# A change to a kernel

A Trainium2 kernel in raw Bass. Each change is traced through the code before it is run; then its result is given, and at the end why.

## The inputs

From the reference program:

~~~python
kernel_name = 'mk_adj_preln_d4_adj_r2_2b8be6'
~~~

The reference program's inputs, by name, type and shape:

~~~text
x: float32 [4096, 128]
adj: float32 [4096, 4096]
L0_gnn_gat_W: float32 [3, 128, 128]
L0_gnn_gat_a: float32 [3, 256, 1]
L0_gnn_edge_Wih: float32 [384, 128]
L0_gnn_edge_Whh: float32 [384, 128]
L0_gnn_edge_bih: float32 [384]
L0_gnn_edge_bhh: float32 [384]
L0_gnn_node_Wih: float32 [384, 128]
L0_gnn_node_Whh: float32 [384, 128]
L0_gnn_node_bih: float32 [384]
L0_gnn_node_bhh: float32 [384]
L1_gnn_weight: float32 [128, 128]
L1_gnn_bias: float32 [128]
L2_gnn_W: float32 [128, 128]
L2_gnn_attn_src: float32 [1, 128]
L2_gnn_attn_dst: float32 [1, 128]
L3_gnn_evals: float32 [4096]
L3_gnn_t: float32 [1]
~~~

## The kernel

This version passes the check below. Parts that the changes do not touch are left out, as marked.

~~~python
from contextlib import ExitStack, nullcontext
import concourse.bass as bass
from concourse import mybir
F32 = mybir.dt.float32
BF16 = mybir.dt.bfloat16
I32 = mybir.dt.int32
ALU = mybir.AluOpType
ACT = mybir.ActivationFunctionType
AX = mybir.AxisListType
P = 128
N = 4096
C = 128
T = N // P
CH = 512
Q = N // CH
B = CH // P
G = T // B
SLOT = B * CH
# ... lines 19 to 24 stand in the diff
STEEP = 2.0 ** 126
NEAR_UNIT = 2.0 ** -64
TINY = 1e-15
MAXNORM = 1.0 - 1e-5
CLIP = 1.0 - 2.0 ** -23
# ... lines 30 to 33 left out
class Chain:
    def __init__(self, engine, sem):
        self.engine, self.sem, self.at, self.n = engine, sem, 0, 0
    def __call__(self, instruction):
        self.n += 1
        instruction.then_inc(self.sem, 1)
        self.engine.wait_ge(self.sem, self.at + self.n)
    def also(self, instruction):
        self.n += 1
        instruction.then_inc(self.sem, 1)
    def enter(self, i, per):
        self.kept, self.per = self.at + self.n, per
        self.at, self.n = i * per + self.kept, 0
    def leave(self, times):
        assert self.n == self.per, (self.n, self.per)
        self.at, self.n = self.kept + times * self.per, 0
class Count:
    def __init__(self):
        self.at, self.n = 0, 0
# ... lines 53 to 56 left out
        self.kept, self.per = self.at + self.n, per
        self.at, self.n = i * per + self.kept, 0
    def leave(self, times):
        assert self.n == self.per, (self.n, self.per)
        self.at, self.n = self.kept + times * self.per, 0
def s_flat(s, i):
# ... lines 63 to 70 stand in the diff
            return ctx.enter_context(nc.sbuf_tensor(name, shape, dt))
        def sem(name):
            return ctx.enter_context(nc.semaphore(name))
        banks = [ctx.enter_context(nc.psum_tensor(f"bank{i}", [P, CH], F32)) for i in range(8)]
        arena = sb("arena", [P, 189 * 256])
        def at(kb, *dims, dt=F32):
            n = 1
            for d in dims:
                n *= d
            words = n if dt == F32 else n // 2
            start = int(kb * 256)
            v = arena[:, start:start + words]
            if dt != F32:
                v = v.bitcast(dt)
            if len(dims) == 1:
                return v
            names = "abcd"[:len(dims)]
            return v.rearrange(f"p ({' '.join(names)}) -> p {' '.join(names)}", **dict(zip(names, dims)))
        ring = [at(8 * s, SLOT) for s in range(G)]
        ring_all = at(0, G * SLOT)
        groups = [r.rearrange("p (b i) -> p b i", b=B) for r in ring]
        X = at(64, T, C)
        R = 80
# ... lines 94 to 100 left out
        sums = at(R + 72, N)
# ... lines 102 to 108 left out
        e_bc = at(R + 32, 2 * HEADS, HALF)
        no_edge, not_positive_edge = (at(R + 80 + 4 * i, HALF, dt=BF16) for i in range(2))
        signed_e = at(R + 88, HALF)
        logits = [at(R + 16, HALF), at(R + 24, HALF), at(R + 96, HALF)]
# ... lines 113 to 117 left out
        supT, attT = at(R + 32, N), at(R + 48, N)
# ... lines 119 to 123 left out
        TMP = at(R + 48, T, C)
        ACC = at(R + 64, T, C)
        chunk = at(R + 80, CH)
        src_bc = at(R + 16, N)
        M2 = at(R, T, C)
        acc4, tmp4, h4 = (at(R + 48 + 2 * i, B, C) for i in range(3))
        hT4 = at(R + 54, CH)
# ... lines 131 to 139 stand in the diff
        wx = [sb(f"wih{i}", [P, 3 * C]) for i in range(2)]
        wh = [sb(f"whh{i}", [P, 3 * C]) for i in range(2)]
        ga = sb("ga", [P, 2 * HEADS])
        U = sb("U", [P, 2 * HEADS])
        bi = sb("bi", [P, 2, 3])
# ... lines 145 to 161 left out
        ones = sb("ones", [P, 1])
        sup_d = nc.dram_tensor("sup_d", (P, CH + N), F32, kind="Internal").ap()
        attT_d = nc.dram_tensor("attT_d", (P, CH + N), F32, kind="Internal").ap()
        hT_d = nc.dram_tensor("hT_d", (P, N), F32, kind="Internal").ap()
        e_d = nc.dram_tensor("e_d", (2 * HEADS, N), F32, kind="Internal").ap()
        nm_d = nc.dram_tensor("nm_d", (HEADS * T, P), F32, kind="Internal").ap()
        gat_d = nc.dram_tensor("gat_d", (3 * T, P), F32, kind="Internal").ap()
        names = """const_loaded edges_sloped src_second_broadcast hw_turned hw_turn_copied sums_copied
            support_group_ready first_dst_loaded first_loaded second_broadcast x_added gru_scaled ln_factors
            squares_ready dve_chain signed_chain plain_chain edges_scaled blocks_cleared edge_cols_copied
            ln_var ln_sd h_ready tiles_turned turn_copied u_ready v_ready v_copied v19_ready masks_ready
            support_copied support_stored edges_summed edges_ready edges_stored edge_cols_turned flag_ready
            e_broadcast logits_ready logits_used row_max_final den_scaled den_ready nm_turned nm_rows_ready
            nm_stored nm_used hw_ready hw_copied probs_ready probs_free heads_ready exponents_ready att_copied
# ... lines 176 to 187 stand in the diff
        freed = [sem(f"tile_freed{i}") for i in range(G)]
# ... lines 189 to 195 stand in the diff
        def settle(engine, name):
            engine.sem_inc(S[name], 1)
        block = ctx.enter_context(nc.Block())
        @block.sync
        def _(sp):
            def load(p, i, g, src):
                sp.wait_ge(freed[g], i + (used[p] + 1))
                dst = ring[g] if p == PASS_GATMAX else groups[g]
                sp.dma_start(dst, src).then_inc(loaded[g], 16)
            for k in range(4):
                sp.dma_start(X[:, G * k:G * k + G, :], x_v[:, G * k:G * k + G, :]).then_inc(x_loaded[k], 16)
            for dst, src in ((ident[:], ident_in), (gwT, gatWT), (ga[:], gata), (not_i[:], notI_in)):
# ... lines 208 to 214 stand in the diff
                        with sp.Fori(0, 4) as i:
                            for g in range(G):
                                n = used[p] + half * 8 + g // 4 + 1
                                for slot, dst, src in (
                                        (g % 4, ring[g % 4], natural[:, bass.ds(i * G + g, 1), half * HALF:(half + 1) * HALF]
                                         .rearrange("p r j -> p (r j)")),
                                        (4 + g % 4, groups[4 + g % 4], v[:, B * g:B * g + B, bass.ds(i * CH + half * 4 * CH, CH)])):
                                    sp.wait_ge(freed[slot], i * 2 + n)
                                    sp.dma_start(dst, src).then_inc(loaded[slot], 16)
                elif p == PASS_GATMAX:
                    for half in range(2):
                        with sp.Fori(0, 4) as i:
                            for g in range(G):
# ... lines 228 to 236 stand in the diff
        def _(pool):
            pool.memset(ones[:], 1.0).then_inc(S["ones_ready"], 1)
            for name, n in (("logits_used", 3), ("probs_free", 4)):
                for _ in range(n):
# ... lines 241 to 256 left out
            any_negative = pool.value_load(flag_i[NEG0:NEG0 + 1, 0:1], min_val=0, max_val=N)
            def broadcast(first_row, half, place, signal):
                for h in range(HEADS):
                    pool.dma_start(e_bc[:, place * HEADS + h, :],
                                   e_d[first_row + h, half * HALF:(half + 1) * HALF].partition_broadcast(P))\
                        .then_inc(S[signal], 16)
# ... lines 263 to 267 left out
            for half in range(2):
# ... lines 269 to 273 left out
                for part in (2 * half, 2 * half + 1):
                    with pool.Fori(0, 2) as i:
                        for g in range(G):
                            n = 16 * (used[PASS_MAX] + 4 * part + g // 4 + 1)
                            if part in (0, 3):
                                pool.wait_ge(loaded[g % 4], i * 32 + n)
# ... lines 280 to 282 left out
                            pool.wait_ge(loaded[4 + g % 4], i * 32 + n)
# ... lines 284 to 304 left out
            def weigh(q, g):
                k = HEADS * g + HEADS - 1
                pool.wait_ge(S["probs_ready"], q * (G * HEADS) + (k + 1))
                pool.wait_ge(S["diagonal_clear"], q * G + (g + 1))
                settle(pool, "pool_settled")
                pool.tensor_tensor(probs[k % 4], probs[k % 4], groups[g], ALU.mult).then_inc(S["last_head_ready"], 1)
            load_nm(0, 0)
            load_nm(1, 1)
            def weigh_pair(qq, more):
                for i in range(2):
                    q = qq * 2 + i
                    for g in range(G):
                        if g == 2:
                            with pool.If(qq) if i == 0 else nullcontext():
                                pool.wait_ge(S["att_copied"], q + 2)
                                settle(pool, "pool_settled")
                                pool.dma_start(attT_d[:, bass.ds(q * CH, CH)], att_c).then_inc(S["att_stored"], 16)
# ... lines 322 to 336 left out
            pool.dma_start(attT_d[:, Q * CH:], att_c).then_inc(S["att_stored"], 16)
            pool.wait_ge(S["support_stored"], 16 * Q)
            for i in range(Q // 2):
                pool.dma_start(supT[:, pieces[i]], sup_d[:, CH + 2 * i * CH:CH + 2 * (i + 1) * CH]).then_inc(cells_loaded[i], 16)
                if i == 0:
                    pool.wait_ge(S["att_stored"], 16 * Q)
# ... lines 343 to 351 left out
            for half, signal in enumerate(("src_broadcast", "src_second_broadcast")):
                pool.dma_start(src_bc[:, half * HALF:(half + 1) * HALF],
                               gat_d[half * (T // 2):(half + 1) * (T // 2), :].rearrange("t p -> (t p)").partition_broadcast(P))\
                    .then_inc(S[signal], 16)
            pool.wait_ge(S["gat_rows_ready"], 2)
# ... lines 357 to 378 stand in the diff
                pool.dma_start(out_v[:, bass.ds(q * B, B), :], X[:, bass.ds(q * B, B), :]).then_inc(S["out_stored"], 16)
            pool.wait_ge(S["out_stored"], 16 * Q)
        @block.tensor
        def _(pe):
# ... lines 383 to 385 left out
            def turn(l):
                for k in range(G):
# ... lines 388 to 390 left out
                    for b in range(B):
                        last = pe.transpose(banks[turned[0] % 2][:, b * P:(b + 1) * P], H[:, B * k + b, :], ident[:])
# ... lines 393 to 404 left out
            def product(p, u, stationary, grows=None):
                def product_chunk(q, grows):
                    for g in range(G):
                        pe.wait_ge(loaded[g], q * 16 + 16 * (used[p] + 1))
# ... lines 409 to 413 left out
                        last.then_inc(freed[g], 1)
# ... lines 415 to 419 left out
            def turn_chunk(q, u):
                pe.wait_ge(S["chunk_evacuated"], q + (8 * u + 1))
                for b in range(B):
                    last = pe.transpose(banks[1][:, b * P:(b + 1) * P], chunk[:, b * P:(b + 1) * P], ident[:])
                last.then_inc(S["chunk_turned"], 1)
# ... lines 425 to 440 left out
            with pe.Fori(0, Q) as q:
                for g in range(G):
                    pe.wait_ge(S["masks_ready"], q * (2 * G) + 2 * (g + 1))
                    for b in range(B):
                        t = B * g + b
                        first, end = t == 0, t == T - 1
# ... lines 447 to 449 left out
                    last.then_inc(freed[g], 1)
# ... lines 451 to 469 left out
            pe.sem_inc(S["support_copied"], 1)
            with pe.Fori(0, Q) as q:
                pe.wait_ge(S["support_copied"], q + 1)
                for g in range(G):
# ... lines 474 to 477 left out
                    last.then_inc(freed[4 + g % 4], 1)
            pe.wait_ge(S["den_ready"], 2)
            pe.transpose(banks[0][0:HEADS * T, 0:P], nmf[:, 2, :], ident[:]).then_inc(S["nm_turned"], 1)
# ... lines 481 to 499 left out
            for _ in range(2):
                pe.sem_inc(S["att_copied"], 1)
            with pe.Fori(0, Q // 2) as qq:
                for i in range(2):
                    q = qq * 2 + i
                    pe.wait_ge(S["att_copied"], q + 1)
                    for k in range(G * HEADS):
# ... lines 507 to 509 left out
                        else:
                            pe.wait_ge(S["last_head_ready"], q * G + (g + 1))
# ... lines 512 to 555 left out
            def hyperbolic(q, first):
                if not first:
                    pe.wait_ge(S["chunk_evacuated"], q)
                for g in range(G):
                    if first:
                        pe.wait_ge(S["tangent_ready"], g + 1)
                    elif g == 6:
                        turn_normalised(q - 1)
                    elif g == 7:
                        project_chunk(q - 1)
                    pe.wait_ge(loaded[g], q * 16 + 16 * (used[PASS_HYP] + 1))
                    for b in range(B):
                        last = pe.matmul(banks[0][:], M1[:, B * g + b, :], groups[g][:, b, :],
                                         start=(g == 0 and b == 0), stop=(g == G - 1 and b == B - 1))
                    last.then_inc(freed[g], 1)
                turn_chunk(q, 0)
            hyperbolic(0, True)
            with pe.Fori(1, Q) as q:
                hyperbolic(q, False)
            turn_normalised(Q - 1)
            project_chunk(Q - 1)
            pe.wait_ge(S["gat_cols_turned"], 1)
            pe.transpose(banks[2][0:T, 0:P], s[:, 9, :], ident[:]).then_inc(S["gat_cols_turned"], 1)
# ... lines 579 to 612 stand in the diff
        @block.scalar
        def _(act):
            def root(l, q):
                act.wait_ge(S["ln_var"], q + (G * l + 1))
                act.activation(ln[:, 1, :], ln[:, 0, :], ACT.Sqrt).then_inc(S["ln_sd"], 1)
            def turn_copy(l, k):
                act.wait_ge(S["tiles_turned"], G * l + k + 1)
                act.activation(HT[:, k * CH:(k + 1) * CH], banks[(G * l + k) % 2][:], ACT.Copy)\
                    .then_inc(S["turn_copied"], 1)
            def evacuate(q, p, u):
                act.wait_ge(freed[G - 1], q + (used[p] + 2))
                act.activation(chunk, banks[0][:], ACT.Copy).then_inc(S["chunk_evacuated"], 1)
                act.wait_ge(S["chunk_turned"], q + (8 * u + 1))
            for q in range(Q):
                root(0, q)
                if q == 0:
                    act.wait_ge(S["u_ready"], 1)
                    act.activation(U[:], banks[4][:, 0:6], ACT.Copy).then_inc(S["u_ready"], 1)
# ... lines 631 to 634 left out
            act.activation(V.rearrange("p t v -> p (t v)"), banks[5][:, 0:6 * T], ACT.Copy).then_inc(S["v_copied"], 1)
            act.wait_ge(S["sums_cleared"], 1)
            with act.Fori(0, Q) as q:
                act.wait_ge(freed[G - 1], q + 2)
                act.activation(sums[0:VC, bass.ds(q * CH, CH)], banks[3][0:VC, :], ACT.Copy).then_inc(S["sums_copied"], 1)
# ... lines 640 to 661 left out
            for part in range(4):
                with act.Fori(0, 2) as i:
                    for g in range(G):
                        if g % 2 == 0:
                            slot = (g + 1) % 4
                            act.wait_ge(loaded[slot], i * 32 + 16 * (used[PASS_MAX] + 4 * part + (g + 1) // 4 + 1))
# ... lines 668 to 670 left out
                            act.activation(not_positive_edge, ring[slot], ACT.Relu, bias=ones[:], scale=-STEEP)\
                                .then_inc(S["no_edge_ready"], 1)
# ... lines 673 to 678 left out
                        if g in (1, 6):
                            with act.If(i) if part == 0 else nullcontext():
                                if g == 1:
                                    act.wait_ge(freed[G - 1], i * 2 + (used[PASS_MAX] + 4 * part + 1))
                                    act.activation(sup_c, banks[2][:], ACT.Copy).then_inc(S["support_copied"], 1)
# ... lines 684 to 686 left out
            act.wait_ge(freed[G - 1], used[PASS_HEADS] + 1)
            act.activation(sup_c, banks[2][:], ACT.Copy).then_inc(S["support_copied"], 1)
            act.wait_ge(S["row_max_final"], 1)
            act.activation(s_flat(s, 0), s_flat(s, 0), ACT.Exp).then_inc(S["den_scaled"], 1)
            act.activation(s_flat(s, 1), s_flat(s, 1), ACT.Exp).then_inc(S["den_scaled"], 1)
# ... lines 692 to 694 left out
            act.activation(rows[:], banks[0][0:HEADS * T, 0:P], ACT.Copy).then_inc(S["nm_rows_ready"], 1)
            for t in range(T):
                act.wait_ge(S["hw_ready"], t + 1)
                act.activation(hW[:, t, :], banks[1 + t % 2][:, 0:HEADS * C], ACT.Copy).then_inc(S["hw_copied"], 1)
            with act.Fori(0, Q // 2) as qq:
                for i in range(2):
                    q = qq * 2 + i
                    for k in range(G * HEADS):
                        act.wait_ge(S["exponents_ready"], q * (G * HEADS * B) + B * (k + 1))
                        flat = probs[k % 4].rearrange("p b i -> p (b i)")
                        act.activation(flat, flat, ACT.Exp).then_inc(S["probs_ready"], 1)
# ... lines 706 to 710 left out
                        if k == 16:
                            with act.If(qq) if i == 0 else nullcontext():
                                act.wait_ge(S["att_stored"], q * 16)
                                settle(act, "act_settled")
            act.wait_ge(S["probs_free"], Q * G * HEADS + 4)
            act.activation(att_c, banks[1][:], ACT.Copy, scale=1.0 / HEADS).then_inc(S["att_copied"], 1)
            def scale_chunk(q):
# ... lines 718 to 720 left out
                for b in range(B):
                    last = act.activation(x_add[:, b * C:(b + 1) * C], banks[3][:, b * C:(b + 1) * C], ACT.Copy,
                                          scale=dg[:, B * q + b:B * q + b + 1])
# ... lines 724 to 740 left out
            for q in range(Q):
                for cell in range(2):
# ... lines 743 to 746 left out
                    act.activation(gr[cell], bank[0][:], ACT.Tanh, bias=bsum[:, cell, 0:1], scale=0.5).then_inc(S["gate_r"], 1)
                    act.activation(gz[cell], bank[1][:], ACT.Tanh, bias=bsum[:, cell, 1:2], scale=0.5).then_inc(S["gate_z"], 1)
# ... lines 749 to 753 left out
                    act.activation(gn[cell], gt[cell], ACT.Tanh, bias=bi[:, cell, 2:3]).then_inc(S["gate_n"], 1)
# ... lines 755 to 782 left out
            with act.Fori(0, Q) as q:
# ... lines 784 to 786 left out
                act.activation(acc4.rearrange("p b c -> p (b c)"), banks[1][:], ACT.Copy).then_inc(S["chunk_stored"], 1)
# ... lines 788 to 794 left out
                act.activation(hT4, banks[5][:], ACT.Copy).then_inc(S["turn_copied"], 1)
                act.wait_ge(S["mx_done"], q + (G + 1))
                act.activation(M2[:, bass.ds(q * B, B), :].rearrange("p b c -> p (b c)"), banks[6][:], ACT.Copy)\
# ... lines 798 to 801 left out
            act.activation(rows[0:T, :], banks[2][0:T, 0:P], ACT.Copy).then_inc(S["gat_rows_ready"], 1)
            for _ in range(2):
                act.sem_inc(S["signs_used"], 1)
            for half in range(2):
                with act.Fori(0, 4) as i:
                    for g in range(G):
                        act.wait_ge(loaded[g], i * 16 + 16 * (used[PASS_GATMAX] + 4 * half + 1))
                        act.wait_ge(S["signs_used"], i * G + (4 * G * half + g + 1))
                        settle(act, "act_settled")
                        act.activation(not_positive[g % 2], ring[g], ACT.Relu, bias=ones[:], scale=-STEEP)\
                            .then_inc(S["signs_ready"], 1)
                        act.wait_ge(S["signs_ready"], i * G + (4 * G * half + g + 1))
                        act.sem_inc(freed[g], 1)
            act.wait_ge(S["gat_cols_turned"], 3)
# ... lines 816 to 867 stand in the diff
                    flat = TMP[:, bass.ds(q * B, B), :].rearrange("p b c -> p (b c)")
                    act.activation(flat, flat, ACT.Exp).then_inc(S["exp_out"], 1)
            with act.Fori(0, Q // 2) as qq:
                for q in (qq * 2, qq * 2 + 1):
                    root(3, q)
                    act.wait_ge(S["ln_factors"], q + (Q + 1))
                    for b in range(B):
                        x_row, h_row = (a[:, bass.ds(q * B + b, 1), :].rearrange("p b c -> p (b c)") for a in (X, H))
                        last = act.activation(h_row, x_row, ACT.Relu, bias=ln[:, 2, b:b + 1], scale=ln[:, 1, b:b + 1])
# ... lines 877 to 879 left out
            act.activation(s[:, 7, :], s[:, 7, :], ACT.Exp).then_inc(S["exp_out"], 1)
            act.wait_ge(S["exp_out"], Q + 1)
            with act.Fori(0, Q) as q:
                evacuate(q, PASS_SPEC, 2)
                for b in range(B):
                    last = act.activation(M1[:, bass.ds(q * B + b, 1), :].rearrange("p b c -> p (b c)"),
                                          banks[1][:, b * C:(b + 1) * C], ACT.Copy,
                                          scale=s[:, 7, :][:, bass.ds(q * B + b, 1)])
                last.then_inc(S["chunk_stored"], 1)
            with act.Fori(0, Q) as q:
# ... lines 890 to 893 left out
        def _(dve):
# ... lines 895 to 942 left out
            v.memset(sums, 0.0).then_inc(S["sums_cleared"], 1)
# ... lines 944 to 957 left out
            with dve.Fori(0, Q) as q:
                ch.enter(q, G)
                for g in range(G):
                    dve.wait_ge(loaded[g], q * 16 + 16)
                    clear_diagonal(q, g, ch)
                    if g >= 2:
                        dve.wait_ge(freed[g - 2], q + 2)
                    else:
                        dve.wait_ge(freed[g + 6], q + 1)
                    v.tensor_scalar(mask_pos[g % 2], groups[g], 0.0, None, ALU.is_gt).then_inc(S["masks_ready"], 1)
# ... lines 968 to 971 left out
            dve.wait_ge(freed[G - 1], Q + 1)
# ... lines 973 to 1039 left out
            def maxima_part(part, link, signed):
                half, on_diagonal = part // 2, part in (0, 3)
                if part % 2 == 0 and signed:
                    dve.wait_ge(S["e_broadcast"], 16 * HEADS * (half + 1))
                    dve.wait_ge(S["second_broadcast"], 16 * HEADS * (half + 1))
                elif part % 2 == 0:
                    dve.wait_ge(S["second_broadcast" if half else "e_broadcast"], 16 * HEADS)
                with dve.Fori(0, 2) as i:
                    link.enter(i, (G + 2 * G * HEADS if signed else G // 2) + 1)
                    for g in range(G):
                        half_rows = ring[g % 4]
                        dve.wait_ge(loaded[g % 4], i * 32 + 16 * (used[PASS_MAX] + 4 * part + g // 4 + 1))
                        if on_diagonal:
                            dve.wait_ge(S["blocks_cleared"], i * G + (2 * G * half + g + 1))
                        if g % 2:
                            dve.wait_ge(S["no_edge_ready"], i * (G // 2) + (G * part + (g + 1) // 2))
# ... lines 1056 to 1073 left out
                        v.sem_inc(freed[g % 4], 1)
# ... lines 1075 to 1107 left out
            def exponents(q, qq, i, k, link, signed):
                g, h = k // HEADS, k % HEADS
                nm, buf = nm_c[i], probs[k % 4]
                if k == 0:
                    dve.wait_ge(nm_loaded[i], qq * (16 * HEADS) + 16 * HEADS)
                if h == 0:
                    dve.wait_ge(loaded[g], q * 16 + 16 * (used[PASS_HEADS] + 1))
                    clear_diagonal(q, g, link)
                    v.sem_inc(S["diagonal_clear"], 1)
# ... lines 1117 to 1127 left out
                if k == LAST - 1:
                    dve.wait_ge(S["exponents_ready"], q * (LAST * B) + LAST * B)
                    v.sem_inc(S["nm_used"], 1)
            def weigh(q, k):
                g, h = k // HEADS, k % HEADS
                if h < HEADS - 1:
                    dve.wait_ge(S["probs_ready"], q * LAST + (k + 1))
                    v.tensor_tensor(probs[k % 4], probs[k % 4], groups[g], ALU.mult).then_inc(S["heads_ready"], 1)
                elif g:
                    dve.wait_ge(S["heads_ready"], q * (G * (HEADS - 1)) + (HEADS - 1) * (g + 1))
                    dve.wait_ge(S["last_head_ready"], q * G + g)
                    v.sem_inc(freed[g - 1], 1)
            def free_last_group(q):
                dve.wait_ge(S["last_head_ready"], q * G + G)
                v.sem_inc(freed[G - 1], 1)
# ... lines 1143 to 1252 left out
            with dve.Fori(0, Q) as q:
# ... lines 1254 to 1256 left out
                dve.wait_ge(S["chunk_stored"], q + 1)
# ... lines 1258 to 1287 left out
            for half in range(2):
                if half:
                    dve.wait_ge(S["src_second_broadcast"], 16)
                with dve.Fori(0, 4) as i:
                    ch.enter(i, G + 1)
                    for g in range(G):
                        dve.wait_ge(S["signs_ready"], i * G + (4 * G * half + g + 1))
                        settle(dve, "dve_settled")
                        ch(v.tensor_tensor_reduce(masked_src, not_positive[g % 2], src_bc[:, half * HALF:(half + 1) * HALF],
                                                  FAR_UNIT, FAR, ALU.add, ALU.min, nmx[:, g:g + 1]))
                        v.sem_inc(S["signs_used"], 1)
                    ch(v.tensor_copy(s[:, 2 + half, :][:, bass.ds(i * G, G)], nmx[:, 0:G]))
# ... lines 1300 to 1304 left out
            ts(sc(3), dg[:], 0.0, None, ALU.is_gt)
            tt(sc(3), sc(3), ecol[:, :, 3], ALU.add)
            ts(sc(3), sc(3), float(N) - 0.5, -BIG, ALU.is_gt, ALU.mult)
            tt(sc(2), sc(2), sc(3), ALU.max)
            tt(sc(4), sc(1), sc(2), ALU.subtract)
# ... lines 1310 to 1352 stand in the diff
                    v.tensor_scalar(TMP[:, tiles, :], ACC[:, tiles, :], 0.0, None, ALU.min).then_inc(S["exp_in"], 1)
                    ch(v.scalar_tensor_tensor(X[:, tiles, :], ACC[:, tiles, :], 0.0, X[:, tiles, :], ALU.max, ALU.add))
            ch.leave(Q // 2)
            with dve.Fori(0, Q // 2) as qq:
                ch.enter(qq, 2 * LINKS_5)
                for q in (qq * 2, qq * 2 + 1):
                    tiles = bass.ds(q * B, B)
# ... lines 1360 to 1366 left out
            with dve.Fori(0, Q) as q:
                dve.wait_ge(S["chunk_turned"], q + (3 * Q + 1))
                settle(dve, "dve_settled")
                x4 = X[:, bass.ds(q * B, B), :]
# ... lines 1371 to 1412 left out
~~~

## The check

Each version is built for the chip and then run in the instruction-level simulator with its race detector on. The run must end, and the outputs must be finite and agree with the reference within bounds. A version can fail by a data race, a semaphore race, a deadlock, NaN or inf, wrong values, a read of memory that it has not written, or a refusal by the build. The simulator fills memory that was never written with NaN and refuses most reads of bytes that still belong to an earlier tile.

## Change 1, to the kernel above

~~~diff
--- before.py
+++ after.py
@@ -19,6 +19,7 @@
 HALF = N // 2
 HEADS = 3
 N_LOADS = 18
+STEPS = 2 * T
 FAR = 3e38
 BIG = 1e30
 FAR_UNIT = 2.0 ** 64
@@ -63,8 +64,8 @@
     return s[:, 3 * i:3 * i + 3, :].rearrange("p a t -> p (a t)")
 def build(nc, x, adj, adjT, diag, gatW, gatWT, gata, wih, whh, bih, bhh, w1, bias1, w2, att_s, att_d,
           evals, t_in, ident_in, notI_in, sel_in, out):
-    PASS_EDGES, PASS_MAX, PASS_HEADS, PASS_HYP, PASS_GATMAX, PASS_GAT, PASS_SPEC, PASS_BACK = range(8)
-    used = [8 * p + 8 * (p > PASS_MAX) for p in range(8)]
+    PASS_EDGES, PASS_MAX, PASS_HEADS, PASS_HYP, PASS_GATMAX, PASS_SPEC, PASS_BACK = range(7)
+    used = [8 * p + 8 * (p > PASS_MAX) for p in range(7)]
     ctx = ExitStack()
     with ctx:
         def sb(name, shape, dt=F32):
@@ -131,9 +132,9 @@
         not_positive = [at(R + 82 + 4 * i, HALF, dt=BF16) for i in range(2)]
         masked_src = at(R + 90, HALF)
         dst_all = [at(R + 48, N), at(R + 32, N)]
-        w_sum = at(R + 98, B, CH)
-        den_c = at(R + 106, CH)[0:1, :]
-        gat_p = [at(R + o, B, CH) for o in (16, 24, 82, 90)]
+        out_c = at(R + 98, HALF)
+        den_c = at(R + 106, CH)
+        gat_p = [at(R + o, HALF) for o in (16, 24, 82, 90)]
         ident = sb("ident", [P, P])
         not_i = sb("not_i", [P, 15 * P], BF16)
         sel = sb("sel", [P, 8])
@@ -176,12 +177,13 @@
             gates_done gate_r gate_z gate_n_in gate_n gru_out gru_turned mx_done mx_copied norms_ready
             norms_rooted tanh_in tanh_out log_in log_out tangent_ready chunk_evacuated chunk_turned
             chunk_stored acc_used gat_cols_turned gat_rows_ready gat_rows_stored src_broadcast gat_max_done
-            dst_loaded gat_slope_ready gat_logit_ready gat_exp_ready gat_w_ready gat_w_free signs_ready
+            dst_loaded gat_turned gat_slope_ready gat_logit_ready gat_exp_ready gat_w_ready gat_w_free signs_ready
             signs_used den_out den_turned exp_in exp_out ready_to_store out_stored ones_ready hT_stored
-            att_stored diagonal_clear last_head_ready gat_summed no_edge_ready den_summed sums_cleared
+            att_stored diagonal_clear last_head_ready no_edge_ready sums_cleared
             pool_settled pe_settled act_settled dve_settled""".split()
         S = {n: sem(n) for n in names}
         loaded = [sem(f"tile_loaded{i}") for i in range(G)]
+        gat_loaded = [sem(f"gat_loaded{i}") for i in range(G)]
         nm_loaded = [sem(f"nm_loaded{i}") for i in range(2)]
         cells_loaded = [sem(f"cells_loaded{i}") for i in range(Q // 2)]
         x_loaded = [sem(f"x_loaded{i}") for i in range(4)]
@@ -189,7 +191,7 @@
         x_v = x.rearrange("(t p) c -> p t c", p=P)
         out_v = out.rearrange("(t p) c -> p t c", p=P)
         natural = adj.rearrange("(r p) j -> p r j", p=P)
-        streams = {PASS_EDGES: adjT, PASS_HEADS: adjT, PASS_HYP: adjT, PASS_GAT: adjT, PASS_SPEC: adj, PASS_BACK: adjT}
+        streams = {PASS_EDGES: adjT, PASS_HEADS: adjT, PASS_HYP: adjT, PASS_SPEC: adj, PASS_BACK: adjT}
         def diagonal_blocks(slot):
             step = CH + P
             return arena[:, slot * SLOT:slot * SLOT + B * step].rearrange("p (b k) -> p b k", k=step)[:, :, 0:P]
@@ -208,7 +210,7 @@
                 sp.dma_start(dst, src).then_inc(S["first_loaded"], 16)
             for g in range(G):
                 sp.sem_inc(freed[g], 1)
-            for p in range(8):
+            for p in range(7):
                 if p == PASS_MAX:
                     v = adjT.rearrange("(t p) i -> p t i", p=P)
                     for half in range(2):
@@ -228,9 +230,21 @@
                                 load(p, i + 4 * half, g,
                                      natural[:, bass.ds(i * G + g, 1), half * HALF:(half + 1) * HALF]
                                      .rearrange("p r j -> p (r j)"))
+                    for n in range(STEPS):
+                        half, t, slot = n // T, n % T, n % G
+                        if n < G:
+                            sp.wait_ge(freed[slot], used[PASS_SPEC] + 1)
+                        else:
+                            sp.wait_ge(S["gat_w_ready"], n - G + 1)
+                        sp.dma_start(ring[slot], adjT[t * P:(t + 1) * P, half * HALF:(half + 1) * HALF])\
+                            .then_inc(gat_loaded[slot], 16)
                 else:
                     v = streams[p].rearrange("(t p) i -> p t i", p=P)
-                    with sp.Fori(0, Q) as q:
+                    if p == PASS_SPEC:
+                        for g in range(G):
+                            sp.wait_ge(S["gat_w_ready"], STEPS - G + g + 1)
+                            sp.dma_start(groups[g], v[:, B * g:B * g + B, 0:CH]).then_inc(loaded[g], 16)
+                    with sp.Fori(1 if p == PASS_SPEC else 0, Q) as q:
                         for g in range(G):
                             load(p, q, g, v[:, B * g:B * g + B, bass.ds(q * CH, CH)])
         @block.gpsimd
@@ -357,22 +371,9 @@
             pool.dma_start(gat_d[T:3 * T, :], rows[0:2 * T, :]).then_inc(S["gat_rows_stored"], 16)
             pool.wait_ge(S["gat_rows_stored"], 32)
             dst_v = gat_d[T:3 * T, :].rearrange("(h t) p -> h (t p)", h=2)
-            for piece, signal in ((slice(0, CH), "first_dst_loaded"), (slice(CH, N), "dst_loaded")):
+            for piece, signal in ((slice(0, HALF), "first_dst_loaded"), (slice(HALF, N), "dst_loaded")):
                 for h in range(2):
                     pool.dma_start(dst_all[h][:, piece], dst_v[h, piece].partition_broadcast(P)).then_inc(S[signal], 16)
-            def sum_weights(q, first):
-                for g in range(1, G):
-                    pool.wait_ge(S["gat_w_ready"], q * G + (g + 1))
-                    if g > 1:
-                        pool.wait_ge(S["gat_summed"], q * (G - 1) + (g - 1))
-                    elif not first:
-                        pool.wait_ge(S["den_summed"], q)
-                    settle(pool, "pool_settled")
-                    pool.tensor_tensor(w_sum, gat_p[0] if g == 1 else w_sum, gat_p[g % 4], ALU.add)\
-                        .then_inc(S["gat_summed"], 1)
-            sum_weights(0, True)
-            with pool.Fori(1, Q) as q:
-                sum_weights(q, False)
             with pool.Fori(0, Q) as q:
                 pool.wait_ge(S["ready_to_store"], q + 1)
                 settle(pool, "pool_settled")
@@ -579,34 +580,46 @@
             pe.wait_ge(S["gat_max_done"], 1)
             pe.transpose(banks[2][0:2 * T, 0:P], s[:, 4:6, :].rearrange("p a t -> p (a t)"), ident[:])\
                 .then_inc(S["gat_cols_turned"], 1)
-            def attend(q, first):
-                if not first:
-                    pe.wait_ge(S["chunk_evacuated"], q + 8)
-                for g in range(G):
-                    pe.wait_ge(S["gat_w_ready"], q * G + (g + 1))
-                    if g == 3 and not first:
-                        finish(q - 1)
-                    for b in range(B):
-                        last = pe.matmul(banks[0][:], M2[:, B * g + b, :], gat_p[g % 4][:, b, :],
-                                         start=(g == 0 and b == 0), stop=(g == G - 1 and b == B - 1))
-                    last.then_inc(S["gat_w_free"], 1)
-                if not first:
-                    pe.wait_ge(S["den_out"], q)
-                pe.wait_ge(S["gat_summed"], q * (G - 1) + (G - 1))
-                for b in range(B):
-                    last = pe.matmul(banks[3][0:1, :], ones[:], w_sum[:, b, :], start=(b == 0), stop=(b == B - 1))
-                last.then_inc(S["den_summed"], 1)
-            def finish(q):
-                turn_chunk(q, 1)
-                pe.wait_ge(S["den_out"], q + 1)
-                settle(pe, "pe_settled")
-                for b in range(B):
-                    last = pe.transpose(banks[4][:, b:b + 1], den_c[0:1, b * P:(b + 1) * P], ident[0:1, 0:1])
+            out_banks = ((0, 1, 2, 3), (5, 6, 7, 0))
+            den_banks = (4, 1)
+            def turn_quarter(half, b):
+                q = B * half + b
+                pe.wait_ge(S["chunk_evacuated"], 8 + q + 1)
+                if q >= 2:
+                    pe.wait_ge(S["chunk_stored"], Q + q - 1)
+                for k in range(B):
+                    last = pe.transpose(banks[2 + b % 2][:, k * P:(k + 1) * P], out_c[:, b * CH + k * P:b * CH + (k + 1) * P], ident[:])
+                last.then_inc(S["chunk_turned"], 1)
+            def turn_denominators(half):
+                pe.wait_ge(S["den_out"], half + 1)
+                if half:
+                    pe.wait_ge(S["acc_used"], half)
+                for b in range(B):
+                    for k in range(B):
+                        last = pe.transpose(banks[4][:, B * b + k:B * b + k + 1], den_c[32 * b:32 * b + 1, k * P:(k + 1) * P],
+                                            ident[32 * b:32 * b + 1, 32 * b:32 * b + 1])
                 last.then_inc(S["den_turned"], 1)
-            attend(0, True)
-            with pe.Fori(1, Q) as q:
-                attend(q, False)
-            finish(Q - 1)
+            for n in range(STEPS):
+                half, t = n // T, n % T
+                buf, first, end = gat_p[n % 4], t == 0, t == T - 1
+                if 4 <= t < 8 and half:
+                    turn_quarter(0, t - 4)
+                if t == 8 and half:
+                    turn_denominators(0)
+                pe.wait_ge(S["gat_w_ready"], n + 1)
+                for b in range(B):
+                    if half and first and b == B - 1:
+                        pe.wait_ge(S["chunk_evacuated"], 8 + 1)
+                    pe.matmul(banks[out_banks[half][b]][:], M2[:, t, :], buf[:, b * CH:(b + 1) * CH], start=first, stop=end)
+                if half and first:
+                    pe.wait_ge(S["chunk_evacuated"], 8 + 2)
+                for b in range(B):
+                    last = pe.matmul(banks[den_banks[half]][32 * b:32 * b + 1, :], ones[:], buf[:, b * CH:(b + 1) * CH],
+                                     start=first, stop=end)
+                last.then_inc(S["gat_w_free"], 1)
+            for b in range(B):
+                turn_quarter(1, b)
+            turn_denominators(1)
             product(PASS_SPEC, 2, H, (S["h_ready"], 3 * G))
             pe.wait_ge(S["chunk_stored"], 3 * Q)
             product(PASS_BACK, 3, M1)
@@ -816,52 +829,54 @@
             act.wait_ge(S["gat_rows_stored"], 16)
             act.activation(rows[0:2 * T, :], banks[2][0:2 * T, 0:P], ACT.Copy).then_inc(S["gat_rows_ready"], 1)
             act.wait_ge(S["first_dst_loaded"], 32)
-            def slopes(q, g, first):
-                if g >= 4 or not first:
-                    act.wait_ge(S["gat_w_free"], q * G + (g - 3))
-                    act.wait_ge(S["gat_summed"], q * (G - 1) + (max(g - 4, 1) if g >= 4 else g - 3))
-                    settle(act, "act_settled")
-                for b in range(B):
-                    act.activation(gat_p[g % 4][:, b, :], dst_all[1][:, bass.ds(q * CH, CH)], ACT.Identity, scale=1.0,
-                                   bias=s[:, 8, B * g + b:B * g + b + 1]).then_inc(S["gat_slope_ready"], 1)
-            def copy_chunk(q):
-                act.wait_ge(S["gat_w_free"], q * G + G)
-                act.activation(chunk, banks[0][:], ACT.Copy).then_inc(S["chunk_evacuated"], 1)
-            def copy_denominators(q):
-                act.wait_ge(S["den_summed"], q + 1)
-                act.activation(den_c, banks[3][0:1, :], ACT.Copy).then_inc(S["den_out"], 1)
-            def store_chunk(q):
+            def slopes(n):
+                half, t = n // T, n % T
+                if n >= 4:
+                    act.wait_ge(S["gat_w_free"], n - 3)
+                if n == T:
+                    act.wait_ge(S["dst_loaded"], 32)
+                act.activation(gat_p[n % 4], dst_all[1][:, half * HALF:(half + 1) * HALF], ACT.Identity, scale=1.0,
+                               bias=s[:, 8, t:t + 1]).then_inc(S["gat_slope_ready"], 1)
+            def copy_out(half):
+                act.wait_ge(S["gat_w_free"], T * (half + 1))
+                if half:
+                    act.wait_ge(S["chunk_turned"], Q + B)
+                for b in range(B):
+                    act.activation(out_c[:, b * CH:(b + 1) * CH], banks[((0, 1, 2, 3), (5, 6, 7, 0))[half][b]][:], ACT.Copy)\
+                        .then_inc(S["chunk_evacuated"], 1)
+            def copy_denominators(half):
+                if half:
+                    act.wait_ge(S["den_turned"], half)
+                for b in range(B):
+                    last = act.activation(den_c[32 * b:32 * b + 1, :], banks[(4, 1)[half]][32 * b:32 * b + 1, :], ACT.Copy)
+                last.then_inc(S["den_out"], 1)
+            def store_quarter(q):
                 act.wait_ge(S["chunk_turned"], q + (8 + 1))
-                act.activation(ACC[:, bass.ds(q * B, B), :].rearrange("p b c -> p (b c)"), banks[1][:], ACT.Copy)\
+                act.activation(ACC[:, q * B:q * B + B, :].rearrange("p b c -> p (b c)"), banks[2 + q % 2][:], ACT.Copy)\
                     .then_inc(S["chunk_stored"], 1)
-                act.wait_ge(S["den_turned"], q + 1)
-                act.activation(s[:, 6, :][:, bass.ds(q * B, B)], banks[4][:, 0:B], ACT.Copy).then_inc(S["acc_used"], 1)
-            def attention(q, first, more):
-                for g in range(G):
-                    if g < G - 1:
-                        slopes(q, g + 1, first)
-                    elif more:
-                        if first:
-                            act.wait_ge(S["dst_loaded"], 32)
-                        slopes(q + 1, 0, False)
-                    act.wait_ge(S["gat_logit_ready"], q * (G * B) + B * (g + 1))
-                    flat = gat_p[g % 4].rearrange("p b i -> p (b i)")
-                    act.activation(flat, flat, ACT.Exp).then_inc(S["gat_exp_ready"], 1)
-                    if not first:
-                        if g == 2:
-                            copy_chunk(q - 1)
-                        if g == 3:
-                            copy_denominators(q - 1)
-                        if g == 6:
-                            store_chunk(q - 1)
-            slopes(0, 0, True)
-            attention(0, True, True)
-            with act.Fori(1, Q - 1) as q:
-                attention(q, False, True)
-            attention(Q - 1, False, False)
-            copy_chunk(Q - 1)
-            copy_denominators(Q - 1)
-            store_chunk(Q - 1)
+            def store_denominators(half):
+                act.wait_ge(S["den_turned"], half + 1)
+                act.activation(s[:, 6, T // 2 * half:T // 2 * (half + 1)], banks[4][:, 0:T // 2], ACT.Copy).then_inc(S["acc_used"], 1)
+            slopes(0)
+            slopes(1)
+            for n in range(STEPS):
+                if n + 2 < STEPS:
+                    slopes(n + 2)
+                act.wait_ge(S["gat_logit_ready"], n + 1)
+                act.activation(gat_p[n % 4], gat_p[n % 4], ACT.Exp).then_inc(S["gat_exp_ready"], 1)
+                if n == T:
+                    copy_out(0)
+                if n == T + 1:
+                    copy_denominators(0)
+                if T + 6 <= n < T + 10:
+                    store_quarter(n - T - 6)
+                if n == T + 10:
+                    store_denominators(0)
+            copy_out(1)
+            copy_denominators(1)
+            for b in range(B):
+                store_quarter(B + b)
+            store_denominators(1)
             with act.Fori(0, Q // 2) as qq:
                 for q in (qq * 2, qq * 2 + 1):
                     act.wait_ge(S["exp_in"], q + 1)
@@ -1310,43 +1325,27 @@
             ts(sc(5), sc(1), SLOPE, None, ALU.mult)
             v.tensor_tensor(sc(5), sc(5), sc(2), ALU.subtract).then_inc(S["gat_max_done"], 1)
             dve.wait_ge(S["first_dst_loaded"], 32)
-            def scores(q, g):
-                buf = gat_p[g % 4]
-                for b in range(B):
-                    dve.wait_ge(S["gat_slope_ready"], q * (G * B) + (B * g + b + 1))
-                    v.scalar_tensor_tensor(buf[:, b, :], dst_all[0][:, bass.ds(q * CH, CH)], s[:, 0, B * g + b:B * g + b + 1],
-                                           buf[:, b, :], ALU.add, ALU.max).then_inc(S["gat_logit_ready"], 1)
-            def weights(q, g):
-                dve.wait_ge(loaded[g], q * 16 + 16 * (used[PASS_GAT] + 1))
-                dve.wait_ge(S["gat_exp_ready"], q * G + (g + 1))
-                settle(dve, "dve_settled")
-                v.scalar_tensor_tensor(gat_p[g % 4], groups[g], 0.0, gat_p[g % 4], ALU.is_gt, ALU.min)\
+            def scores(n):
+                half, t, buf = n // T, n % T, gat_p[n % 4]
+                if n == T:
+                    dve.wait_ge(S["dst_loaded"], 32)
+                dve.wait_ge(S["gat_slope_ready"], n + 1)
+                v.scalar_tensor_tensor(buf, dst_all[0][:, half * HALF:(half + 1) * HALF], s[:, 0, t:t + 1], buf,
+                                       ALU.add, ALU.max).then_inc(S["gat_logit_ready"], 1)
+            scores(0)
+            for n in range(STEPS):
+                if n + 1 < STEPS:
+                    scores(n + 1)
+                dve.wait_ge(gat_loaded[n % G], 16 * (n // G + 1))
+                dve.wait_ge(S["gat_exp_ready"], n + 1)
+                v.scalar_tensor_tensor(gat_p[n % 4], ring[n % G], 0.0, gat_p[n % 4], ALU.is_gt, ALU.min)\
                     .then_inc(S["gat_w_ready"], 1)
-                if g:
-                    dve.wait_ge(S["gat_w_ready"], q * G + g)
-                    v.sem_inc(freed[g - 1], 1)
-            def attention(q, more, first=False):
-                for g in range(G):
-                    if g < G - 1:
-                        scores(q, g + 1)
-                    elif more:
-                        if first:
-                            dve.wait_ge(S["dst_loaded"], 32)
-                        scores(q + 1, 0)
-                    weights(q, g)
-                dve.wait_ge(S["gat_w_ready"], q * G + G)
-                v.sem_inc(freed[G - 1], 1)
-            scores(0, 0)
-            attention(0, True, True)
-            with dve.Fori(1, Q - 1) as q:
-                attention(q, True)
-            attention(Q - 1, False)
             with dve.Fori(0, Q // 2) as qq:
                 ch.enter(qq, 8)
                 for q in (qq * 2, qq * 2 + 1):
                     tiles = bass.ds(q * B, B)
                     dve.wait_ge(S["chunk_stored"], q + (Q + 1))
-                    dve.wait_ge(S["acc_used"], q + 1)
+                    dve.wait_ge(S["acc_used"], 2)
                     ts(c4(6), sc(6)[:, tiles], 1e-8, None, ALU.add)
                     ch(v.reciprocal(c4(6), c4(6)))
                     tt(ACC[:, tiles, :], ACC[:, tiles, :], wide4(c4(6)), ALU.mult)
~~~

### Trace

1. Hunks in order.
 - `STEPS = 2 * T` = 64.
 - PASS_GAT goes; SPEC and BACK become 5 and 6.
 - `w_sum` gives way to `out_c` (R+98, 8 KiB). `den_c` covers all partitions. `gat_p` becomes flat [P, 2048].
 - Semaphores: `gat_summed` and `den_summed` go; `gat_turned` and eight `gat_loaded` come.
 - SP: 64 row-block loads, and a special first trip of SPEC.
 - Pool: dst pieces become halves; the weight sums go.
 - PE: output banks 0-3 then 5, 6, 7, 0; denominators in banks 4 then 1; new transposes.
 - ACT and DVE: unrolled steps; `acc_used` is awaited at 2.

2. Pass numbering. `used` is 0, 8, 24, 32, 40, 48, 56. After GATMAX each `freed[g]` is 1+48 = 49, and the first gat loads wait for `used[PASS_SPEC] + 1` = 49. SPEC trip 0 adds to `loaded[g]` without touching `freed`; PE waits 16*49, which is that load. Trip 1 then waits 1+48+1 = 50, met by PE's first SPEC release. BACK waits 57 = 49+8. Counts close.

3. Ring slots. Load n=8 waits `gat_w_ready` >= 1, so weights(0) has read slot 0. Load n=63 waits 56, which is weights(55) on slot 7. DVE waits `gat_loaded[n % G]` at 16*(n//G+1), and a slot's next DMA cannot start before that read, so no two DMAs share a semaphore in flight. SPEC's slot g waits 56+g+1, which is weights(56+g). [128, 2048] fits `ring` since SLOT = 2048. Closed.

4. Space. `gat_p` covers R+16..32 and R+82..98, `out_c` R+98..106, `den_c` R+106..108. R+108 = 188 of 189 KiB. `dst_all` is R+32..64, ACC R+64..80, M2 R..16: disjoint. Old contents `src_bc`, `not_positive` and `masked_src` are last used by DVE before `gat_max_done`, which precedes the transposes, `rows`, and `first_dst_loaded`, awaited by ACT before slopes(0).

5. Buffers of the pipeline. slopes(n) waits `gat_w_free` n-3, meaning PE finished step n-4, which itself followed weights(n-4). scores(n) waits slope n+1, Exp waits logit n+1, weights waits exp n+1, PE waits w n+1. n=0, n=32 and n=63 all fit. `dst_loaded` 32 is awaited at n=T by both readers; slopes(32) is issued at ACT's n=30, scores(32) at DVE's n=31. Columns below 2048 come from the first piece. Closed.

6. Do settle's removals open a hole? All the new waits have constant values, and each is written directly before the dependent instruction. `settle` only increments a semaphore that the printed code never awaits. Nothing printed makes data depend on it.

7. PSUM turnover at n=T=32. PE writes banks 5, 6, 7, then bank 0 after `chunk_evacuated` >= 9 (eight came from the hyperbolic pass, so copy b=0 is done). Bank 1 takes denominators after >= 10, copy b=1. ACT's copy_out(0) waits `gat_w_free` 32, step 31 complete; it follows Exp(32), which PE step 32 needs first. No cycle.

8. Suspicion: `turn_quarter(0, 0)` writes bank 2 after waiting only for 9, while bank 2 is the third copy (11). At that point PE has passed step T+3's wait for `gat_w_ready` >= 36. weights(35) waited for Exp(35), which ACT issued after all four copies of copy_out(0). The Trainium skill gives ScalarE a strict FIFO queue, and the unchanged code likewise increments only on `last` of several activations. Copies are over before the transpose; bank 3 closes the same way.

9. Later quarters. q=2 waits `chunk_stored` Q+1: quarter 0 read from bank 2. q=4 waits Q+3: quarter 2. `out_c` is refilled by copy_out(1) only after `chunk_turned` 12, the fourth quarter. Totals after: evacuated 16, turned 16, stored 16, matching the SPEC product's 17+q and DVE's q+Q+1.

10. Deadlock test. PE before step T+6 awaits store_quarter(0), at ACT's n=T+6. Before it, slopes(T+8) needs `gat_w_free` T+5 (PE has T+6), and Exp(T+6) needs scores(T+6), which sits behind weights(T+4) only. store_quarter(0) needs turned 9, done at t=4. Quarter 3 at t=7 awaits store_quarter(1), at n=T+7: slopes(T+9) needs w_free T+6, PE has T+7. store_quarter(3) at T+9 needs w_free T+8 and turned 12, both reachable after t=7. store_denominators(0) at T+10 follows PE's t=8. The tail runs copy_out(1), copies, quarters 4-7 in alternation, then denominators. No cycle.

11. Denominators. Each M=1 matmul writes partition 32b of one bank with `start=first`. The skill's zero region is bank × quadrant, so four groups in four quadrants do not clear one another; column starts 0/32/64/96 are legal there. Bank 4 is copied by ACT (after w_free 32) before `den_out` 1 lets PE write its transposes. `acc_used` 1 protects bank 4 from the second set, and `den_turned` 1 protects `den_c`. Column 4b+k of 16 goes to `s[:, 6, 16*half + 4b+k]`, the right token tile.

12. Suspicion: `turn_denominators` reads rows 32b of `den_c` and `ident`, four row tiles, all writing bank 4 over 128 partitions. The PSUM page warns that TensorE writes from different row tiles into one bank can collide, since software must order them. No wait separates b=3 of one group from b=0 of the next tile. On silicon this is a real hazard: single-column outputs are in the silently-wrong range for sums, though these are separate columns and overwrites. Whether the simulator's detector holds two instructions of the one in-order PE queue against each other is not shown; their bytes are disjoint. Operands are legal: both on the same 32-aligned partition, and the diagonal element of `ident` is 1. This stays a risk rather than a finding.

13. Tail. SPEC's bank 0 follows `chunk_evacuated` 16; `turn_chunk` in bank 1 follows `den_out` 2, both already awaited by PE. DVE divides after `acc_used` 2 and `chunk_stored` q+9. Pool's removed sums leave no remaining printed waiter on `gat_summed` or `den_summed`. TMP over `dst_all[0]` is written by DVE after its own scores. Closed.

14. Weighing. Every count and buffer closes. The riskiest access is bank 2's transpose in step 8, closed by PE's `pe.wait_ge(S["gat_w_ready"], n + 1)` through ACT order. Step 12's row tiles in bank 4, at start partitions up to 96, remain the one doubt, as a bank conflict or a build refusal. A pass is forecast.

Verdict before the run: it passes the check (chance of passing: 70 in 100).

### Result

The version failed with a data race.

~~~text
PsumBankConflict: PSUM bank conflict (core 0): PE WRITE(bank4) and the earlier PE WRITE(bank4) both use PSUM bank 4, partitions 0-31, and nothing orders them: the earlier instruction is PE instruction #2634 and engine PE is only synchronized with PE instructions through #2606. PSUM collision: two Tensor Engine matmuls from different row tiles (stationary operands at SBUF partitions 0 and 32, tiling mode 32x128) write the same PSUM bank quadrant (partitions 0-127 and 0-127) without ordering. The PE array runs different row tiles of one tiling mode concurrently; on trn2 this is NRT error 1004 (PSUM_COLLISION) at 4 or more fp32 columns per matmul and silently wrong sums at 1-2 columns.
Prior Instruction I-3521 :  PE Matmult out=[dt.float32@bank4_set+3:[[512, 128], [1, 1]]] in=[dt.float32@ident_set:[[128, 1], [1, 1]], dt.float32@arena_set+48000:[[48384, 1], [1, 128]]] start_tensor_calc=True stop_tensor_calc=True is_transpose=True tile_size=(32, 128) tile_position=(0, 0) 
Current Instruction I-3522 :  PE Matmult out=[dt.float32@bank4_set+4:[[512, 128], [1, 1]]] in=[dt.float32@ident_set+4128:[[128, 1], [1, 1]], dt.float32@arena_set+1595904:[[48384, 1], [1, 128]]] start_tensor_calc=True stop_tensor_calc=True is_transpose=True tile_size=(32, 128) tile_position=(32, 0) 
~~~

## Trying a fix

Step 12 found this: in `turn_denominators`, I-3521 (b=0, SBUF partition 0) and I-3522 (b=1, partition 32) are different row tiles writing bank 4 unordered. The repair makes PE await each tile's last transpose, counted on the unused `gat_turned`, for the first three tiles.

~~~diff
--- before.py
+++ after.py
@@ -596,8 +596,10 @@
                     pe.wait_ge(S["acc_used"], half)
                 for b in range(B):
+                    if b:
+                        pe.wait_ge(S["gat_turned"], half * (B - 1) + b)
                     for k in range(B):
                         last = pe.transpose(banks[4][:, B * b + k:B * b + k + 1], den_c[32 * b:32 * b + 1, k * P:(k + 1) * P],
                                             ident[32 * b:32 * b + 1, 32 * b:32 * b + 1])
-                last.then_inc(S["den_turned"], 1)
+                    last.then_inc(S["gat_turned" if b < B - 1 else "den_turned"], 1)
             for n in range(STEPS):
                 half, t = n // T, n % T
~~~

Each half adds three to `gat_turned`: the waits are 1, 2, 3 and then 4, 5, 6, each met by a transpose already issued, so no cycle arises. The fourth tile still raises `den_turned` once, after the others have completed, and `acc_used` 1 separates the halves. No space is taken. The run stopped before the second half's tail and the SPEC hand-over, so a hidden fault there is the main risk; their counts close on paper. Chance of passing: 84 in 100.

The patched version passed the check.

The run confirms that the waits on `gat_turned`, which await the last transpose of the first three row tiles of each half and not of the fourth, order the four row tiles in `turn_denominators`, and that the second half's tail and the SPEC hand-over, which the forecast doubted, pass the check too; the patched version was not run on a chip. The patch cures the fault. It gives up the overlap of the four row tiles and keeps the rest of the change. The printed code shows no second place to mend.

## Why change 1 failed

The PSUM page decides the case: different row tiles may not access one bank at the same time, and software has to order them. Before the change, `finish` read only `den_c[0:1, ...]` and `ident[0:1, 0:1]`, so all its transposes into `banks[4]` shared one row tile.

A chip is at risk too: the message gives error 1004 at 4 or more fp32 columns per matmul and silently wrong sums at 1-2. These transposes write one column each.

The trace in hindsight. Step 12 found the place and the rule, then dropped it: "Whether the simulator's detector holds two instructions of the one in-order PE queue against each other is not shown; their bytes are disjoint." It assumed that queue order and separate bytes might excuse the pair. The PSUM page rules out both: collisions go by bank × quadrant, and for row tiles "it's up to software to ensure synchronization between them". `32 * b` on the input side, `banks[4]` on the output side and no wait in the loop were enough to forecast a failure. The step also misnamed the boundary: `b` is the outer loop and `k` the inner, so the pair is k=3 of one `b` and k=0 of the next.

Step 14 then ranked the bank 2 transpose as riskiest and left the real fault as a doubt.

Step 11's checks of bank 4 hold but say nothing of row tiles; its four matmuls at output partitions 32*b are column tiles, which the PSUM page allows in one bank. The patched version leaves those matmuls as they were.

To carry over. When PE instructions of one tiling mode take operands from different 32-partition row groups, check that each row group writes its own PSUM bank or quadrant, or is ordered by a wait or an explicit drain; separate columns and PE queue order do not suffice, while different column tiles may share a bank.
